# A change to a kernel

A Trainium2 kernel in raw Bass. Each change is traced through the code before it is run; then its result is given, and at the end why.

## The inputs

From the reference program:

~~~python
kernel_name = 'mk_perceiver_d1_seqx_r4_d71b80'
~~~

The reference program's inputs, by name, type and shape:

~~~text
x: float32 [1, 128, 256]
ctx_1024: float32 [1, 12544, 256]
L0_xattn_w_sim: float32 [768]
L0_xattn_b_sim: float32 [1]
L0_xattn_W_qv: float32 [1024, 256]
L0_xattn_b_qv: float32 [256]
L0_attn_Wq: float32 [256, 256]
L0_attn_bq: float32 [256]
L0_attn_Wk: float32 [256, 256]
L0_attn_bk: float32 [256]
L0_attn_Wv: float32 [256, 256]
L0_attn_bv: float32 [256]
L0_attn_Wo: float32 [256, 256]
L0_attn_bo: float32 [256]
L0_ffn_W_r: float32 [256, 256]
L0_ffn_W_k: float32 [256, 256]
L0_ffn_W_v: float32 [256, 256]
L0_ffn_mu_r: float32 [256]
L0_ffn_mu_k: float32 [256]
~~~

## The kernel

This version passes the check below. Parts that the changes do not touch are left out, as marked.

~~~python
from contextlib import ExitStack
import numpy as np
import concourse.bass as bass
from concourse import mybir
P = 128
F32 = mybir.dt.float32
F32R = mybir.dt.float32r
BF16 = mybir.dt.bfloat16
ALU = mybir.AluOpType
ACT = mybir.ActivationFunctionType
AX_X = mybir.AxisListType.X
L = 128
D = 256
DH = D // P
HEADS = 16
HEAD_D = D // HEADS
S = 12544
TILES = 4
CHUNK = TILES * P
FULL = S // CHUNK
LAST_TILES = (S - FULL * CHUNK) // P
CHUNKS = FULL + 1
ITEM = CHUNK * DH
PAIRS = FULL // 2
GROUPS = PAIRS + 1
EXPS = 2 + PAIRS
RING = 10
PAIR_BUFS = 4
TURNED_BUFS = 4
LATE = CHUNKS - 2
EPS = 1e-5
WARM_START, WARM_MAX, WARM_NORM_1, WARM_COPY, WARM_NORM_2, WARM_SHIFT = 9, 6, 2, 2, 8, 4
WARM_Q, WARM_HEADS = 2, 2
FAR_BELOW = 3.0e38
WB_QV = 0
WB_Q = 4 * DH
WB_K = WB_Q + DH
WB_V = WB_K + DH
WB_O = WB_V + DH
WB_FK = WB_O + DH
WB_FR = WB_FK + DH
WB_FV = WB_FR + DH
WB = WB_FV + DH
VC_W1, VC_W2, VC_W3, VC_MUR, VC_MUK = (DH * n for n in range(5))
BR_QV, BR_O, BR_Q, BR_K, BR_V, BR_SIM = (D * n for n in range(6))
BR = 5 * D + 1
C_MASK, C_COS, C_SIN, C_ALL = 0, P, P + D, P + 2 * D
def build(nc, x, keys_in, keys_last_in, rows_in, rows_last_in, weights_in, vec_in, bias_in, const_in, out):
    keys_full = keys_in.rearrange("(k p) n -> k p n", p=P)
    rows_full = rows_in.rearrange("(k p) n -> k p n", p=P)
    def tiles_of(k):
        return LAST_TILES if k == CHUNKS - 1 else TILES
    def width_of(k):
        return tiles_of(k) * P
    def is_native(k):
        return k % 4 == 0
    native_before = [sum(is_native(j) for j in range(k)) for k in range(CHUNKS + 1)]
    split_before = [k - native_before[k] for k in range(CHUNKS + 1)]
    KEY_SPLITS = split_before[CHUNKS]
    def group_of(k):
        return k // 2
    def exp_of(k):
        return k if k < 2 else 2 + (k - 2) // 2
    def exp_columns(e):
        first = e if e < 2 else 2 + 2 * (e - 2)
        last = first if e < 2 else min(first + 1, CHUNKS - 1)
        return first * CHUNK, last * CHUNK + width_of(last)
    with ExitStack() as stack:
        def sb(name, shape, dt=F32):
            return stack.enter_context(nc.sbuf_tensor(name, shape, dt))
        def ps(name, shape, dt=F32):
            return stack.enter_context(nc.psum_tensor(name, shape, dt))
        def sem(name):
            return stack.enter_context(nc.semaphore(name))
# ... lines 75 to 83 left out
        bias = sb("bias", [1, BR])
        x_sb = sb("x_sb", [P, D])
        raw = sb("raw", [P, RING, ITEM])
        pair = sb("pair", [P, PAIR_BUFS, 2, ITEM], F32R)
        neg_scores = sb("neg_scores", [P, S])
        turned_high = sb("turned_high", [P, TURNED_BUFS, CHUNK], F32R)
        turned_low = sb("turned_low", [P, TURNED_BUFS, CHUNK], F32R)
        neg_max = sb("neg_max", [P, GROUPS + 1])
        row_sum = sb("row_sum", [P, EXPS])
        low_part = sb("low_part", [P, D])
        acc = sb("acc", [P, D])
# ... lines 95 to 101 left out
        normed_t = sb("normed_t", [P, 2, DH, P])
# ... lines 103 to 107 left out
        sim_max = sb("sim_max", [P, 1])
# ... lines 109 to 112 left out
        hc_hat_t = sb("hc_hat_t", [P, DH, P])
        total_inv = sb("total_inv", [P, 1])
        hq = sb("hq", [P, D])
        hq_t = sb("hq_t", [P, DH, P])
        h_hq_t = sb("h_hq_t", [P, DH, P])
        x1 = sb("x1", [P, D])
        with_cos = sb("with_cos", [P, 2, D])
        with_sin = sb("with_sin", [P, 2, D])
        rotated = sb("rotated", [P, 2, D])
        v = sb("v", [P, D])
        q_rot_t = sb("q_rot_t", [P, DH, P])
        kv = sb("kv", [P, DH, P])
        heads_t = sb("heads_t", [P, DH, P])
        x2 = sb("x2", [P, D])
        shifted = sb("shifted", [P, DH, P + 1])
        step_t = sb("step_t", [P, DH, P])
        xk_t = sb("xk_t", [P, DH, P])
        xr_t = sb("xr_t", [P, DH, P])
        k_relu = sb("k_relu", [P, DH, P])
        k_act = sb("k_act", [P, DH, P])
        gate = sb("gate", [P, D])
        mixed_out = sb("mixed_out", [P, D])
        x3 = sb("x3", [P, D])
        scores_ps = ps("scores_ps", [P, 3, 2 * CHUNK])
        mixed_ps = ps("mixed_ps", [P, CHUNK])
        side_ps = ps("side_ps", [P, CHUNK])
        banks = [scores_ps[:, g, h * CHUNK:(h + 1) * CHUNK] for g in range(3) for h in range(2)]
        probs_turned_ps = banks[0:TURNED_BUFS]
        late_ps = banks[4][:, 0:D]
        batt_ps = banks[5]
        hw1_ps = side_ps[:, D:D + 1]
        hcq_ps = side_ps[:, 0:D]
        turn_ps = banks[0][:, 0:D].rearrange("p (a l) -> p a l", a=DH)
        tail_idle_ps = banks[1]
# ... lines 147 to 159 left out
        w_qv_loaded = sem("w_qv_loaded")
# ... lines 161 to 180 left out
        high_done = sem("high_done")
        pool_high_done = sem("pool_high_done")
        low_done = sem("low_done")
        pair_used = sem("pair_used")
        native_done = sem("native_done")
        max_done = sem("max_done")
        exp_done = sem("exp_done")
        probs_turned_done = sem("probs_turned_done")
        probs_high_done = sem("probs_high_done")
        probs_low_done = sem("probs_low_done")
# ... lines 191 to 193 left out
        hw1_done = sem("hw1_done")
        sim_max_done = sem("sim_max_done")
# ... lines 196 to 201 left out
        hc_hat_done = sem("hc_hat_done")
# ... lines 203 to 235 left out
        block = stack.enter_context(nc.Block())
        def slot(item):
            return item % RING
        def loads(item):
            return 16 * (item // RING + 1)
        def keys_part(buf, k, a):
            return buf[:, a * width_of(k):(a + 1) * width_of(k)]
        def rows_tile(buf, t):
            return buf[:, t * D:(t + 1) * D]
        @block.sync
        def _(sp):
            def wait_for_slot(item):
                before = item - RING
                if before < 0:
                    return
                if before >= CHUNKS:
                    sp.wait_ge(low_done, KEY_SPLITS + before - CHUNKS + 1)
                elif is_native(before):
                    sp.wait_ge(native_done, native_before[before] + 1)
                else:
                    sp.wait_ge(low_done, split_before[before] + 1)
            sp.dma_start(x_sb[:, :], x).then_inc(x_loaded, 16)
            for k in range(CHUNKS):
                wait_for_slot(k)
                src = keys_full[k] if k < FULL else keys_last_in
                sp.dma_start(raw[:, slot(k), 0:width_of(k) * DH], src).then_inc(loaded[slot(k)], 16)
            blocks_in = weights_in.rearrange("p (b n) -> p b n", b=WB)
            for k in range(CHUNKS):
                item = CHUNKS + k
                wait_for_slot(item)
                src = rows_full[k] if k < FULL else rows_last_in
                sp.dma_start(raw[:, slot(item), 0:tiles_of(k) * D], src).then_inc(loaded[slot(item)], 16)
                if k == 5:
                    sp.dma_start(w[:, 0:WB_Q, :], blocks_in[:, 0:WB_Q, :]).then_inc(w_qv_loaded, 16)
                if k == 12:
                    sp.dma_start(w[:, WB_Q:WB, :], blocks_in[:, WB_Q:WB, :]).then_inc(w_loaded, 16)
                    sp.dma_start(const[:, :], const_in).then_inc(const_loaded, 16)
            sp.wait_ge(x3_done, DH)
            sp.dma_start(out, x3[:, :]).then_inc(out_stored, 16)
            sp.wait_ge(out_stored, 16)
        @block.gpsimd
        def _(pool):
            nc.gpsimd.memset(minus_half[:, :], -0.5).then_inc(minus_half_set, 1)
            nc.gpsimd.memset(ident[:, :], 0.0).then_inc(ident_zeroed, 1)
            pool.wait_ge(ident_zeroed, 1)
            nc.gpsimd.affine_select(out=ident[:, :], in_=ident[:, :], compare_op=ALU.not_equal, fill=1.0, base=0,
                                    pattern=[[-1, P]], channel_multiplier=1).then_inc(ident_done, 1)
            nc.gpsimd.memset(shifted[:, :, 0:1], 0.0).then_inc(shift_zeroed, 1)
            pool.wait_ge(minus_half_set, 1)
            def power(n):
                pool.wait_ge(var_done, n + 1)
                nc.gpsimd.tensor_tensor(out=ln_rstd[:, n:n + 1], in0=ln_var[:, n:n + 1], in1=minus_half[:, :],
                                        op=ALU.pow).then_inc(rstd_done, 1)
            power(0)
            for k in range(FULL):
                item, use = CHUNKS + k, KEY_SPLITS + k
                pool.wait_ge(loaded[slot(item)], loads(item))
                pool.wait_ge(pair_used, use - PAIR_BUFS + 1)
                nc.gpsimd.tensor_copy(out=pair[:, use % PAIR_BUFS, 0, 2 * D:4 * D], in_=raw[:, slot(item), 2 * D:4 * D])\
                    .then_inc(pool_high_done, 1)
            power(1)
            power(2)
        @block.scalar
        def _(act):
            act.wait_ge(minus_half_set, 1)
            nc.scalar.activation(warm[:, :], minus_half[:, :], ACT.Exp)
            act.dma_start(vec[:, :], vec_in).then_inc(vec_loaded, 16)
            act.dma_start(bias[:, :], bias_in).then_inc(bias_loaded, 16)
            def take_high(item, use, columns):
                act.wait_ge(loaded[slot(item)], loads(item))
                if use >= PAIR_BUFS:
                    act.wait_ge(pair_used, use - PAIR_BUFS + 1)
                nc.scalar.activation(pair[:, use % PAIR_BUFS, 0, 0:columns], raw[:, slot(item), 0:columns], ACT.Copy)\
                    .then_inc(high_done, 1)
            def keys_high(k):
                take_high(k, split_before[k], width_of(k) * DH)
            def rows_high(k):
                take_high(CHUNKS + k, KEY_SPLITS + k, 2 * D)
            def exps(e):
                first, last = exp_columns(e)
                nc.scalar.activation(neg_scores[:, first:last], neg_scores[:, first:last], ACT.Exp,
                                     bias=neg_max[:, GROUPS:GROUPS + 1], scale=-1.0,
                                     accum_out=row_sum[:, e:e + 1]).then_inc(exp_done, 1)
            def probs_high(k):
                act.wait_ge(probs_turned_done, k + 1)
                if k >= TURNED_BUFS:
                    act.wait_ge(pair_used, KEY_SPLITS + k - TURNED_BUFS + 1)
                nc.scalar.activation(turned_high[:, k % TURNED_BUFS, 0:width_of(k)],
                                     probs_turned_ps[k % TURNED_BUFS][:, 0:width_of(k)], ACT.Copy)\
                    .then_inc(probs_high_done, 1)
            keys_high(1)
            act.wait_ge(q_done, 1)
            nc.scalar.activation(q_high[:, :, :], q_t[:, :, :], ACT.Copy).then_inc(q_high_done, 1)
            nc.scalar.activation(normed_t[:, 0, :, :], side_ps[:, 0:D].rearrange("p (a l) -> p a l", a=DH),
                                 ACT.Copy).then_inc(normed_t_done, 1)
            for k in range(2, CHUNKS):
                if not is_native(k):
                    keys_high(k)
            rows_high(0)
            rows_high(1)
            act.wait_ge(max_done, GROUPS + 1)
            exps(0)
            exps(1)
            probs_high(0)
            exps(2)
            probs_high(1)
            rows_high(2)
            rows_high(3)
            for k in range(2, CHUNKS):
                if k % 2 == 0 and k + 2 < CHUNKS:
                    exps(exp_of(k + 2))
                probs_high(k)
                if k == 4:
                    act.wait_ge(batt_max_done, 1)
                    nc.scalar.activation(batt[:, :], sim_max[:, :], ACT.Exp, bias=batt_neg_max[:, :])\
                        .then_inc(batt_done, 1)
                if k == 8:
                    act.wait_ge(hc_bar_scaled, 1)
                    for a in range(DH):
                        nc.scalar.activation(hc_hat_t[:, a, :], normed_t[:, 0, a, :], ACT.Identity,
                                             scale=hc_bar[:, a:a + 1]).then_inc(hc_hat_done, 1)
                if k + 2 < CHUNKS:
                    rows_high(k + 2)
            act.wait_ge(pair_used, KEY_SPLITS + LATE)
            act.wait_ge(total_inv_done, 1)
            nc.scalar.activation(low_part[:, :], mixed_ps[:, D:2 * D], ACT.Copy, scale=total_inv[:, :])\
                .then_inc(low_part_done, 1)
            nc.scalar.activation(sigmoid_warm[:, :], minus_half[:, :], ACT.Sigmoid)
            act.wait_ge(hq_turned, 1)
            nc.scalar.activation(hq_t[:, :, :], turn_ps, ACT.Copy).then_inc(hq_t_done, 1)
            act.wait_ge(normed_done, 2)
            nc.scalar.activation(x1[:, :], hcq_ps, ACT.Copy).then_inc(x1_done, 1)
            act.wait_ge(normed_turned, 2)
            nc.scalar.activation(normed_t[:, 1, :, :], turn_ps, ACT.Copy).then_inc(normed_t_done, 1)
            act.wait_ge(v_projected, 1)
            nc.scalar.activation(v[:, :], v_ps, ACT.Copy).then_inc(v_done, 1)
            act.wait_ge(q_rot_turned, 1)
            nc.scalar.activation(q_rot_t[:, :, :], turn_ps, ACT.Copy).then_inc(q_rot_t_done, 1)
            act.wait_ge(heads_done, 1)
            nc.scalar.activation(heads_t[:, :, :], heads_ps, ACT.Copy).then_inc(heads_copied, 1)
            act.wait_ge(normed_done, 3)
            nc.scalar.activation(x2[:, :], x2_ps, ACT.Copy).then_inc(x2_done, 1)
            act.wait_ge(shift_zeroed, 1)
            act.wait_ge(normed_turned, 3)
            for a in range(DH):
                nc.scalar.activation(shifted[:, a, 1:P + 1], turn_ps[:, a, :], ACT.Copy).then_inc(shifted_done, 1)
            for b in range(DH):
                act.wait_ge(k_projected, b + 1)
                nc.scalar.activation(k_relu[:, b, :], k_t_ps[b], ACT.Relu).then_inc(k_relu_done, 1)
            act.wait_ge(r_projected, 1)
            nc.scalar.activation(gate[:, :], r_ps, ACT.Sigmoid).then_inc(gate_done, 1)
        @block.vector
        def _(dve):
            def layer_norm(n, source):
                nc.vector.bn_stats(ln_six[:, n, :], source).then_inc(stats_done, 1)
                dve.wait_ge(stats_done, n + 1)
                nc.vector.bn_aggr(ln_mv[:, n, :], ln_six[:, n, :]).then_inc(mv_done, 1)
                dve.wait_ge(mv_done, n + 1)
                nc.vector.tensor_scalar_add(ln_var[:, n:n + 1], ln_mv[:, n, 1:2], EPS).then_inc(var_done, 1)
                dve.wait_ge(rstd_done, n + 1)
                nc.vector.tensor_scalar(normed[:, n, :], source, ln_mv[:, n, 0:1], ln_rstd[:, n:n + 1],
                                        ALU.subtract, ALU.mult).then_inc(normed_done, 1)
            def take_low(item, use, columns):
                dve.wait_ge(high_done, use + 1)
                nc.vector.tensor_tensor(out=pair[:, use % PAIR_BUFS, 1, 0:columns], in0=raw[:, slot(item), 0:columns],
                                        in1=pair[:, use % PAIR_BUFS, 0, 0:columns].bitcast(F32), op=ALU.subtract)\
                    .then_inc(low_done, 1)
            def keys_low(k):
                take_low(k, split_before[k], width_of(k) * DH)
            def rows_low(k):
                if k < FULL:
                    dve.wait_ge(pool_high_done, k + 1)
                take_low(CHUNKS + k, KEY_SPLITS + k, tiles_of(k) * D)
            def running_max(g):
                last = min(2 * g + 1, CHUNKS - 1)
                first_col, last_col = 2 * g * CHUNK, last * CHUNK + width_of(last)
                if is_native(last):
                    dve.wait_ge(native_done, native_before[last + 1])
                else:
                    dve.wait_ge(pair_used, split_before[last + 1])
                dve.wait_ge(max_done, g + 1)
                nc.vector.tensor_scalar(neg_scores[:, first_col:last_col], scores_ps[:, g % 3, 0:last_col - first_col],
                                        -1.0, neg_max[:, g:g + 1], ALU.mult, ALU.min,
                                        accum_out=neg_max[:, g + 1:g + 2]).then_inc(max_done, 1)
            def probs_low(k):
                dve.wait_ge(probs_high_done, k + 1)
                nc.vector.tensor_tensor(out=turned_low[:, k % TURNED_BUFS, 0:width_of(k)],
                                        in0=probs_turned_ps[k % TURNED_BUFS][:, 0:width_of(k)],
                                        in1=turned_high[:, k % TURNED_BUFS, 0:width_of(k)].bitcast(F32),
                                        op=ALU.subtract).then_inc(probs_low_done, 1)
            nc.vector.memset(idle[:, :], 0.0).then_inc(idle_zeroed, 1)
            nc.vector.memset(neg_max[:, 0:1], FAR_BELOW).then_inc(max_done, 1)
            nc.vector.memset(ones[:, :], 1.0).then_inc(ones_set, 1)
            dve.wait_ge(x_loaded, 16)
# ... lines 430 to 438 left out
            nc.vector.tensor_tensor(out=q_low[:, :, :], in0=q_t[:, :, :], in1=q_high[:, :, :].bitcast(F32),
                                    op=ALU.subtract).then_inc(q_low_done, 1)
            keys_low(1)
            for g in range(GROUPS):
                for k in (2 * g + 2, 2 * g + 3):
                    if k < CHUNKS and not is_native(k):
                        keys_low(k)
                running_max(g)
            dve.wait_ge(hw1_done, 1)
            dve.wait_ge(max_done, GROUPS + 1)
            nc.vector.tensor_tensor(out=sim_max[:, :], in0=hw1_ps, in1=neg_max[:, GROUPS:GROUPS + 1],
                                    op=ALU.subtract).then_inc(sim_max_done, 1)
            rows_low(0)
            rows_low(1)
            probs_low(0)
            probs_low(1)
            rows_low(2)
            rows_low(3)
            for k in range(2, CHUNKS):
                if k == 3:
                    dve.wait_ge(sim_max_spread, 1)
                    nc.vector.tensor_reduce(batt_neg_max[:, :], batt_ps[:, 0:P], axis=AX_X, op=ALU.max,
                                            negate=True).then_inc(batt_max_done, 1)
                if k == 7:
                    dve.wait_ge(hc_bar_done, 1)
# ... lines 464 to 467 left out
                if k == CHUNKS - 2:
                    dve.wait_ge(exp_done, EXPS)
                    nc.vector.tensor_reduce(total[:, :], row_sum[:, :], axis=AX_X, op=ALU.add).then_inc(total_done, 1)
                    dve.wait_ge(total_done, 1)
                    nc.vector.reciprocal(total_inv[:, :], total[:, :]).then_inc(total_inv_done, 1)
                probs_low(k)
                if k + 2 < CHUNKS:
                    rows_low(k + 2)
            dve.wait_ge(total_inv_done, 1)
            dve.wait_ge(low_part_done, 1)
            nc.vector.scalar_tensor_tensor(acc[:, :], mixed_ps[:, 0:D], total_inv[:, :], low_part[:, :],
                                           ALU.mult, ALU.add).then_inc(acc_done, 1)
            dve.wait_ge(acc_done, 1)
            dve.wait_ge(pair_used, KEY_SPLITS + CHUNKS)
            nc.vector.scalar_tensor_tensor(hq[:, :], late_ps, total_inv[:, :], acc[:, :],
                                           ALU.mult, ALU.add).then_inc(hq_done, 1)
            dve.wait_ge(hq_t_done, 1)
            nc.vector.tensor_tensor(out=h_hq_t[:, :, :], in0=normed_t[:, 0, :, :], in1=hq_t[:, :, :],
                                    op=ALU.mult).then_inc(h_hq_done, 1)
            dve.wait_ge(hcq_done, 1)
            layer_norm(1, hcq_ps)
# ... lines 489 to 510 left out
            for mixed_t, col, done in ((xk_t, VC_MUK, xk_done), (xr_t, VC_MUR, xr_done)):
                for a in range(DH):
                    dve.wait_ge(step_done, a + 1)
                    nc.vector.scalar_tensor_tensor(mixed_t[:, a, :], step_t[:, a, :], vec[:, col + a:col + a + 1],
                                                   shifted[:, a, 0:P], ALU.mult, ALU.add).then_inc(done, 1)
            for b in range(DH):
                dve.wait_ge(k_relu_done, b + 1)
# ... lines 518 to 520 left out
            for c in range(DH):
                dve.wait_ge(mix_done, c + 1)
                nc.vector.tensor_tensor(out=mixed_out[:, c * P:(c + 1) * P], in0=mix_ps[c],
                                        in1=gate[:, c * P:(c + 1) * P], op=ALU.mult).then_inc(mixed_out_done, 1)
            dve.wait_ge(x2_done, 1)
            for c in range(DH):
# ... lines 527 to 530 left out
        def _(pe):
            def keep_warm(n, where):
                for _ in range(n):
                    nc.tensor.matmul(where, idle[:, 0:P], idle[:, :], start=True, stop=True)
            def turn_square(source):
                for a in range(DH):
                    last = nc.tensor.transpose(turn_ps[:, a, :], source[:, a * P:(a + 1) * P], ident[:, :])
                return last
            def add_bias(out_ps, col, start=True):
                nc.tensor.matmul(out_ps, ones[0:1, :], bias[0:1, col:col + D], start=start, stop=False)
            def scores(k):
                width = width_of(k)
                at = (k % 2) * CHUNK
                out_ps = scores_ps[:, group_of(k) % 3, at:at + width]
                if group_of(k) >= 3 and k % 2 == 0:
                    pe.wait_ge(max_done, group_of(k) - 3 + 2)
                if is_native(k):
                    pe.wait_ge(loaded[slot(k)], loads(k))
                    for a in range(DH):
                        last = nc.tensor.matmul(out_ps, q_t[:, a, :], keys_part(raw[:, slot(k), :], k, a),
                                                start=(a == 0), stop=(a == DH - 1))
                    last.then_inc(native_done, 1)
                    return
                use = split_before[k]
                high, low = pair[:, use % PAIR_BUFS, 0, :], pair[:, use % PAIR_BUFS, 1, :]
                pe.wait_ge(high_done, use + 1)
                for a in range(DH):
                    nc.tensor.matmul(out_ps, q_high[:, a, :], keys_part(high, k, a), start=(a == 0), stop=False)
                for a in range(DH):
                    nc.tensor.matmul(out_ps, q_low[:, a, :], keys_part(high, k, a), start=False, stop=False)
                pe.wait_ge(low_done, use + 1)
                for a in range(DH):
                    last = nc.tensor.matmul(out_ps, q_high[:, a, :], keys_part(low, k, a), start=False,
                                            stop=(a == DH - 1))
                last.then_inc(pair_used, 1)
            def turn_probs(k):
                pe.wait_ge(exp_done, exp_of(k) + 1)
                if k >= TURNED_BUFS:
                    pe.wait_ge(probs_low_done, k - TURNED_BUFS + 1)
                for t in range(tiles_of(k)):
                    col = k * CHUNK + t * P
                    last = nc.tensor.transpose(probs_turned_ps[k % TURNED_BUFS][:, t * P:(t + 1) * P],
                                               neg_scores[:, col:col + P], ident[:, :])
                last.then_inc(probs_turned_done, 1)
            def mix(k):
                use = KEY_SPLITS + k
                both = pair[:, use % PAIR_BUFS, :, :]
                high = pair[:, use % PAIR_BUFS, 0, :]
                low = pair[:, use % PAIR_BUFS, 1, :]
                pe.wait_ge(low_done, use + 1)
                pe.wait_ge(probs_low_done, k + 1)
                for t in range(tiles_of(k)):
                    probs_high = turned_high[:, k % TURNED_BUFS, t * P:(t + 1) * P]
                    probs_low = turned_low[:, k % TURNED_BUFS, t * P:(t + 1) * P]
                    end = t == tiles_of(k) - 1
                    if k < LATE:
                        nc.tensor.matmul(mixed_ps[:, :].rearrange("p (h d) -> p h d", h=2), probs_high,
                                         both[:, :, t * D:(t + 1) * D], start=(k == 0 and t == 0), stop=False)
                        last = nc.tensor.matmul(mixed_ps[:, 0:D], probs_low, rows_tile(high, t), start=False,
                                                stop=(k == LATE - 1 and end))
                    else:
                        nc.tensor.matmul(late_ps, probs_high, rows_tile(high, t), start=(k == LATE and t == 0),
                                         stop=False)
                        nc.tensor.matmul(late_ps, probs_high, rows_tile(low, t), start=False, stop=False)
                        last = nc.tensor.matmul(late_ps, probs_low, rows_tile(high, t), start=False,
                                                stop=(k == CHUNKS - 1 and end))
                last.then_inc(pair_used, 1)
            def features(kind, source, halves=range(DH), start=False, stop=False):
                for a in halves:
                    last = nc.tensor.matmul(hcq_ps, source[:, a, :], w[:, WB_QV + kind * DH + a, :],
                                            start=start and a == 0, stop=stop and a == DH - 1)
                return last
# ... lines 603 to 616 left out
            pe.wait_ge(vec_loaded, 16)
            pe.wait_ge(bias_loaded, 16)
            pe.wait_ge(normed_t_done, 1)
            for a in range(DH):
                nc.tensor.matmul(hw1_ps, normed_t[:, 0, a, :], vec[:, VC_W1 + a:VC_W1 + a + 1],
                                 start=(a == 0), stop=False)
            nc.tensor.matmul(hw1_ps, ones[0:1, :], bias[0:1, BR_SIM:BR_SIM + 1],
                             start=False, stop=True).then_inc(hw1_done, 1)
            keep_warm(WARM_MAX, mixed_ps[:, :])
            turn_probs(0)
            turn_probs(1)
            mix(0)
            turn_probs(2)
            turn_probs(3)
            mix(1)
            for k in range(2, CHUNKS):
                if k + 2 < CHUNKS:
                    turn_probs(k + 2)
                if k == 2:
                    pe.wait_ge(sim_max_done, 1)
                    nc.tensor.matmul(batt_ps[:, 0:P], sim_max[:, 0:1].to_broadcast([P, P]), ident[:, :],
                                     start=True, stop=True).then_inc(sim_max_spread, 1)
                if k == 6:
                    pe.wait_ge(batt_done, 1)
# ... lines 641 to 643 left out
                    nc.tensor.matmul(batt_ps[:, DH:DH + 1], ones[:, :], batt[:, :], start=True, stop=True)\
                        .then_inc(hc_bar_done, 1)
                if k == 10:
                    pe.wait_ge(w_qv_loaded, 16)
                    features(0, normed_t[:, 0, :, :], start=True)
                    add_bias(hcq_ps, BR_QV, start=False)
                    nc.tensor.matmul(hcq_ps, ident[:, :], x_sb[:, :], start=False, stop=False)
                    pe.wait_ge(hc_hat_done, DH)
                    features(3, hc_hat_t)
                mix(k)
            pe.wait_ge(hq_done, 1)
            turn_square(hq).then_inc(hq_turned, 1)
            pe.wait_ge(hq_t_done, 1)
            features(1, hq_t)
            pe.wait_ge(h_hq_done, 1)
            features(2, h_hq_t, stop=True).then_inc(hcq_done, 1)
            for out_ps, col in ((q_ps, BR_Q), (k_ps, BR_K), (v_ps, BR_V), (x2_ps, BR_O)):
                add_bias(out_ps, col)
# ... lines 662 to 716 left out
def constants():
    c = np.zeros((P, C_ALL), np.float32)
    head = np.arange(P) // HEAD_D
    c[:, C_MASK:C_MASK + P] = (head[:, None] == head[None, :]) * np.float32(HEAD_D ** -0.5)
    power = np.arange(0, HEAD_D, 2).astype(np.float64)
    freqs = np.where(power < 10, 10000.0 ** -power, 0.0).astype(np.float32)
    angles = np.arange(L, dtype=np.float32)[:, None] * freqs[None, :]
    cos, sin = np.cos(angles), np.sin(angles)
    c[:, C_COS:C_COS + D] = np.tile(np.repeat(cos, 2, axis=1), (1, HEADS))
    c[:, C_SIN:C_SIN + D] = np.tile(np.stack([-sin, sin], axis=-1).reshape(L, HEAD_D), (1, HEADS))
    return c
def kernel(**inputs):
# ... lines 729 to 731 left out
    def blocks(m):
        return [m[i:i + P] for i in range(0, m.shape[0], P)]
# ... lines 734 to 738 left out
    at = FULL * CHUNK
# ... lines 740 to 753 left out
    args = [nc.dram_tensor(name, value.shape, F32, kind="ExternalInput").ap() for name, value in arrays.items()]
    out = nc.dram_tensor("out_dram", (L, D), F32, kind="ExternalOutput").ap()
# ... lines 756 to 759 left out
~~~

## The check

Each version is built for the chip and then run in the instruction-level simulator with its race detector on. The run must end, and the outputs must be finite and agree with the reference within bounds. A version can fail by a data race, a semaphore race, a deadlock, NaN or inf, wrong values, a read of memory that it has not written, or a refusal by the build. The simulator fills memory that was never written with NaN and refuses most reads of bytes that still belong to an earlier tile.

## Change 1, to the kernel above

~~~diff
--- before.py
+++ after.py
@@ -22,14 +22,12 @@
 CHUNKS = FULL + 1
 ITEM = CHUNK * DH
 PAIRS = FULL // 2
-GROUPS = PAIRS + 1
-EXPS = 2 + PAIRS
-RING = 10
-PAIR_BUFS = 4
+RING = 8
+PAIR_BUFS = 6
 TURNED_BUFS = 4
 LATE = CHUNKS - 2
 EPS = 1e-5
-WARM_START, WARM_MAX, WARM_NORM_1, WARM_COPY, WARM_NORM_2, WARM_SHIFT = 9, 6, 2, 2, 8, 4
+WARM_START, WARM_NORM_1, WARM_COPY, WARM_NORM_2, WARM_SHIFT = 9, 2, 2, 8, 4
 WARM_Q, WARM_HEADS = 2, 2
 FAR_BELOW = 3.0e38
 WB_QV = 0
@@ -53,18 +51,26 @@
     def width_of(k):
         return tiles_of(k) * P
     def is_native(k):
-        return k % 4 == 0
+        return k % 8 == 0
     native_before = [sum(is_native(j) for j in range(k)) for k in range(CHUNKS + 1)]
     split_before = [k - native_before[k] for k in range(CHUNKS + 1)]
+    split_chunks = [k for k in range(CHUNKS) if not is_native(k)]
     KEY_SPLITS = split_before[CHUNKS]
-    def group_of(k):
-        return k // 2
-    def exp_of(k):
-        return k if k < 2 else 2 + (k - 2) // 2
-    def exp_columns(e):
-        first = e if e < 2 else 2 + 2 * (e - 2)
-        last = first if e < 2 else min(first + 1, CHUNKS - 1)
-        return first * CHUNK, last * CHUNK + width_of(last)
+    USES = KEY_SPLITS + CHUNKS
+    pool_low_uses = [split_before[k] for k in range(CHUNKS) if k % 4 == 3] + [KEY_SPLITS, KEY_SPLITS + 1]
+    pool_lows_before = [sum(u < use for u in pool_low_uses) for use in range(USES + 1)]
+    dve_lows_before = [use - pool_lows_before[use] for use in range(USES + 1)]
+    WHOLE_HIGHS = 3
+    evictions = [(k, k + 1) for k in range(0, CHUNKS - 3, 2)] + [(k,) for k in range(CHUNKS - 3, CHUNKS)]
+    EVICTIONS = len(evictions)
+    eviction_of = {k: e for e, chunks in enumerate(evictions) for k in chunks}
+    exp_columns = [(0, CHUNK // 2), (CHUNK // 2, CHUNK), (CHUNK, 2 * CHUNK)] \
+        + [(k * CHUNK, min((k + 2) * CHUNK, S)) for k in range(2, CHUNKS, 2)]
+    EXPS = len(exp_columns)
+    parts = [(0, 0, 2), (0, 2, 4)] + [(k, 0, tiles_of(k)) for k in range(1, CHUNKS)]
+    part_exp = [0, 1, 2] + [3 + (k - 2) // 2 for k in range(2, CHUNKS)]
+    def parts_of(k):
+        return [p for p, part in enumerate(parts) if part[0] == k]
     with ExitStack() as stack:
         def sb(name, shape, dt=F32):
             return stack.enter_context(nc.sbuf_tensor(name, shape, dt))
@@ -88,7 +94,7 @@
         neg_scores = sb("neg_scores", [P, S])
         turned_high = sb("turned_high", [P, TURNED_BUFS, CHUNK], F32R)
         turned_low = sb("turned_low", [P, TURNED_BUFS, CHUNK], F32R)
-        neg_max = sb("neg_max", [P, GROUPS + 1])
+        neg_max = sb("neg_max", [P, EVICTIONS + 1])
         row_sum = sb("row_sum", [P, EXPS])
         low_part = sb("low_part", [P, D])
         acc = sb("acc", [P, D])
@@ -116,8 +122,10 @@
         hq_t = sb("hq_t", [P, DH, P])
         h_hq_t = sb("h_hq_t", [P, DH, P])
         x1 = sb("x1", [P, D])
-        with_cos = sb("with_cos", [P, 2, D])
-        with_sin = sb("with_sin", [P, 2, D])
+        def over_scores(at, a, n):
+            return neg_scores[:, at:at + a * n].rearrange("p (a n) -> p a n", a=a)
+        with_cos = over_scores(0, 2, D)
+        with_sin = over_scores(2 * D, 2, D)
         rotated = sb("rotated", [P, 2, D])
         v = sb("v", [P, D])
         q_rot_t = sb("q_rot_t", [P, DH, P])
@@ -125,11 +133,11 @@
         heads_t = sb("heads_t", [P, DH, P])
         x2 = sb("x2", [P, D])
         shifted = sb("shifted", [P, DH, P + 1])
-        step_t = sb("step_t", [P, DH, P])
-        xk_t = sb("xk_t", [P, DH, P])
-        xr_t = sb("xr_t", [P, DH, P])
-        k_relu = sb("k_relu", [P, DH, P])
-        k_act = sb("k_act", [P, DH, P])
+        step_t = over_scores(4 * D, DH, P)
+        xk_t = over_scores(5 * D, DH, P)
+        xr_t = over_scores(6 * D, DH, P)
+        k_relu = over_scores(7 * D, DH, P)
+        k_act = over_scores(8 * D, DH, P)
         gate = sb("gate", [P, D])
         mixed_out = sb("mixed_out", [P, D])
         x3 = sb("x3", [P, D])
@@ -140,7 +148,7 @@
         probs_turned_ps = banks[0:TURNED_BUFS]
         late_ps = banks[4][:, 0:D]
         batt_ps = banks[5]
-        hw1_ps = side_ps[:, D:D + 1]
+        hw1_ps = banks[3][:, 0:1]
         hcq_ps = side_ps[:, 0:D]
         turn_ps = banks[0][:, 0:D].rearrange("p (a l) -> p a l", a=DH)
         tail_idle_ps = banks[1]
@@ -181,6 +189,7 @@
         high_done = sem("high_done")
         pool_high_done = sem("pool_high_done")
         low_done = sem("low_done")
+        pool_low_done = sem("pool_low_done")
         pair_used = sem("pair_used")
         native_done = sem("native_done")
         max_done = sem("max_done")
@@ -242,6 +251,11 @@
             return buf[:, a * width_of(k):(a + 1) * width_of(k)]
         def rows_tile(buf, t):
             return buf[:, t * D:(t + 1) * D]
+        def wait_for_low(engine, use):
+            if use in pool_low_uses:
+                engine.wait_ge(pool_low_done, pool_lows_before[use] + 1)
+            else:
+                engine.wait_ge(low_done, dve_lows_before[use] + 1)
         @block.sync
         def _(sp):
             def wait_for_slot(item):
@@ -249,11 +263,11 @@
                 if before < 0:
                     return
                 if before >= CHUNKS:
-                    sp.wait_ge(low_done, KEY_SPLITS + before - CHUNKS + 1)
+                    wait_for_low(sp, KEY_SPLITS + before - CHUNKS)
                 elif is_native(before):
                     sp.wait_ge(native_done, native_before[before] + 1)
                 else:
-                    sp.wait_ge(low_done, split_before[before] + 1)
+                    wait_for_low(sp, split_before[before])
             sp.dma_start(x_sb[:, :], x).then_inc(x_loaded, 16)
             for k in range(CHUNKS):
                 wait_for_slot(k)
@@ -265,7 +279,7 @@
                 wait_for_slot(item)
                 src = rows_full[k] if k < FULL else rows_last_in
                 sp.dma_start(raw[:, slot(item), 0:tiles_of(k) * D], src).then_inc(loaded[slot(item)], 16)
-                if k == 5:
+                if k == 1:
                     sp.dma_start(w[:, 0:WB_Q, :], blocks_in[:, 0:WB_Q, :]).then_inc(w_qv_loaded, 16)
                 if k == 12:
                     sp.dma_start(w[:, WB_Q:WB, :], blocks_in[:, WB_Q:WB, :]).then_inc(w_loaded, 16)
@@ -287,7 +301,13 @@
                 nc.gpsimd.tensor_tensor(out=ln_rstd[:, n:n + 1], in0=ln_var[:, n:n + 1], in1=minus_half[:, :],
                                         op=ALU.pow).then_inc(rstd_done, 1)
             power(0)
-            for k in range(FULL):
+            for use in pool_low_uses:
+                item = CHUNKS + use - KEY_SPLITS if use >= KEY_SPLITS else split_chunks[use]
+                pool.wait_ge(high_done, use + 1)
+                nc.gpsimd.tensor_tensor(out=pair[:, use % PAIR_BUFS, 1, :], in0=raw[:, slot(item), :],
+                                        in1=pair[:, use % PAIR_BUFS, 0, :].bitcast(F32), op=ALU.subtract)\
+                    .then_inc(pool_low_done, 1)
+            for k in range(WHOLE_HIGHS, FULL):
                 item, use = CHUNKS + k, KEY_SPLITS + k
                 pool.wait_ge(loaded[slot(item)], loads(item))
                 pool.wait_ge(pair_used, use - PAIR_BUFS + 1)
@@ -310,18 +330,19 @@
             def keys_high(k):
                 take_high(k, split_before[k], width_of(k) * DH)
             def rows_high(k):
-                take_high(CHUNKS + k, KEY_SPLITS + k, 2 * D)
+                take_high(CHUNKS + k, KEY_SPLITS + k, ITEM if k < WHOLE_HIGHS else 2 * D)
             def exps(e):
-                first, last = exp_columns(e)
+                first, last = exp_columns[e]
                 nc.scalar.activation(neg_scores[:, first:last], neg_scores[:, first:last], ACT.Exp,
-                                     bias=neg_max[:, GROUPS:GROUPS + 1], scale=-1.0,
+                                     bias=neg_max[:, EVICTIONS:EVICTIONS + 1], scale=-1.0,
                                      accum_out=row_sum[:, e:e + 1]).then_inc(exp_done, 1)
-            def probs_high(k):
-                act.wait_ge(probs_turned_done, k + 1)
+            def probs_high(p):
+                k, first, last = parts[p]
+                act.wait_ge(probs_turned_done, p + 1)
                 if k >= TURNED_BUFS:
                     act.wait_ge(pair_used, KEY_SPLITS + k - TURNED_BUFS + 1)
-                nc.scalar.activation(turned_high[:, k % TURNED_BUFS, 0:width_of(k)],
-                                     probs_turned_ps[k % TURNED_BUFS][:, 0:width_of(k)], ACT.Copy)\
+                nc.scalar.activation(turned_high[:, k % TURNED_BUFS, first * P:last * P],
+                                     probs_turned_ps[p % TURNED_BUFS][:, first * P:last * P], ACT.Copy)\
                     .then_inc(probs_high_done, 1)
             keys_high(1)
             act.wait_ge(q_done, 1)
@@ -331,20 +352,21 @@
             for k in range(2, CHUNKS):
                 if not is_native(k):
                     keys_high(k)
-            rows_high(0)
-            rows_high(1)
-            act.wait_ge(max_done, GROUPS + 1)
+            for k in range(WHOLE_HIGHS):
+                rows_high(k)
+            act.wait_ge(max_done, EVICTIONS + 1)
             exps(0)
             exps(1)
             probs_high(0)
             exps(2)
             probs_high(1)
-            rows_high(2)
+            exps(3)
+            probs_high(2)
             rows_high(3)
             for k in range(2, CHUNKS):
                 if k % 2 == 0 and k + 2 < CHUNKS:
-                    exps(exp_of(k + 2))
-                probs_high(k)
+                    exps(part_exp[k + 3])
+                probs_high(k + 1)
                 if k == 4:
                     act.wait_ge(batt_max_done, 1)
                     nc.scalar.activation(batt[:, :], sim_max[:, :], ACT.Exp, bias=batt_neg_max[:, :])\
@@ -403,25 +425,28 @@
             def keys_low(k):
                 take_low(k, split_before[k], width_of(k) * DH)
             def rows_low(k):
-                if k < FULL:
-                    dve.wait_ge(pool_high_done, k + 1)
+                if WHOLE_HIGHS <= k < FULL:
+                    dve.wait_ge(pool_high_done, k - WHOLE_HIGHS + 1)
                 take_low(CHUNKS + k, KEY_SPLITS + k, tiles_of(k) * D)
-            def running_max(g):
-                last = min(2 * g + 1, CHUNKS - 1)
-                first_col, last_col = 2 * g * CHUNK, last * CHUNK + width_of(last)
+            def running_max(e):
+                first, last = evictions[e][0], evictions[e][-1]
+                first_col, last_col = first * CHUNK, last * CHUNK + width_of(last)
+                scores_at = first % 2 * CHUNK
                 if is_native(last):
                     dve.wait_ge(native_done, native_before[last + 1])
                 else:
                     dve.wait_ge(pair_used, split_before[last + 1])
-                dve.wait_ge(max_done, g + 1)
-                nc.vector.tensor_scalar(neg_scores[:, first_col:last_col], scores_ps[:, g % 3, 0:last_col - first_col],
-                                        -1.0, neg_max[:, g:g + 1], ALU.mult, ALU.min,
-                                        accum_out=neg_max[:, g + 1:g + 2]).then_inc(max_done, 1)
-            def probs_low(k):
-                dve.wait_ge(probs_high_done, k + 1)
-                nc.vector.tensor_tensor(out=turned_low[:, k % TURNED_BUFS, 0:width_of(k)],
-                                        in0=probs_turned_ps[k % TURNED_BUFS][:, 0:width_of(k)],
-                                        in1=turned_high[:, k % TURNED_BUFS, 0:width_of(k)].bitcast(F32),
+                dve.wait_ge(max_done, e + 1)
+                nc.vector.tensor_scalar(neg_scores[:, first_col:last_col],
+                                        scores_ps[:, first // 2 % 3, scores_at:scores_at + last_col - first_col],
+                                        -1.0, neg_max[:, e:e + 1], ALU.mult, ALU.min,
+                                        accum_out=neg_max[:, e + 1:e + 2]).then_inc(max_done, 1)
+            def probs_low(p):
+                k, first, last = parts[p]
+                dve.wait_ge(probs_high_done, p + 1)
+                nc.vector.tensor_tensor(out=turned_low[:, k % TURNED_BUFS, first * P:last * P],
+                                        in0=probs_turned_ps[p % TURNED_BUFS][:, first * P:last * P],
+                                        in1=turned_high[:, k % TURNED_BUFS, first * P:last * P].bitcast(F32),
                                         op=ALU.subtract).then_inc(probs_low_done, 1)
             nc.vector.memset(idle[:, :], 0.0).then_inc(idle_zeroed, 1)
             nc.vector.memset(neg_max[:, 0:1], FAR_BELOW).then_inc(max_done, 1)
@@ -439,20 +464,19 @@
             nc.vector.tensor_tensor(out=q_low[:, :, :], in0=q_t[:, :, :], in1=q_high[:, :, :].bitcast(F32),
                                     op=ALU.subtract).then_inc(q_low_done, 1)
             keys_low(1)
-            for g in range(GROUPS):
-                for k in (2 * g + 2, 2 * g + 3):
-                    if k < CHUNKS and not is_native(k):
-                        keys_low(k)
-                running_max(g)
-            dve.wait_ge(hw1_done, 1)
-            dve.wait_ge(max_done, GROUPS + 1)
-            nc.vector.tensor_tensor(out=sim_max[:, :], in0=hw1_ps, in1=neg_max[:, GROUPS:GROUPS + 1],
-                                    op=ALU.subtract).then_inc(sim_max_done, 1)
-            rows_low(0)
-            rows_low(1)
+            for e, chunks in enumerate(evictions):
+                for k in chunks:
+                    if k + 2 < CHUNKS and not is_native(k + 2) and split_before[k + 2] not in pool_low_uses:
+                        keys_low(k + 2)
+                running_max(e)
+            rows_low(2)
             probs_low(0)
             probs_low(1)
-            rows_low(2)
+            dve.wait_ge(hw1_done, 1)
+            dve.wait_ge(max_done, EVICTIONS + 1)
+            nc.vector.tensor_tensor(out=sim_max[:, :], in0=hw1_ps, in1=neg_max[:, EVICTIONS:EVICTIONS + 1],
+                                    op=ALU.subtract).then_inc(sim_max_done, 1)
+            probs_low(2)
             rows_low(3)
             for k in range(2, CHUNKS):
                 if k == 3:
@@ -470,7 +494,7 @@
                     nc.vector.tensor_reduce(total[:, :], row_sum[:, :], axis=AX_X, op=ALU.add).then_inc(total_done, 1)
                     dve.wait_ge(total_done, 1)
                     nc.vector.reciprocal(total_inv[:, :], total[:, :]).then_inc(total_inv_done, 1)
-                probs_low(k)
+                probs_low(k + 1)
                 if k + 2 < CHUNKS:
                     rows_low(k + 2)
             dve.wait_ge(total_inv_done, 1)
@@ -541,9 +565,9 @@
             def scores(k):
                 width = width_of(k)
                 at = (k % 2) * CHUNK
-                out_ps = scores_ps[:, group_of(k) % 3, at:at + width]
-                if group_of(k) >= 3 and k % 2 == 0:
-                    pe.wait_ge(max_done, group_of(k) - 3 + 2)
+                out_ps = scores_ps[:, k // 2 % 3, at:at + width]
+                if k >= 6:
+                    pe.wait_ge(max_done, eviction_of[k - 6] + 2)
                 if is_native(k):
                     pe.wait_ge(loaded[slot(k)], loads(k))
                     for a in range(DH):
@@ -558,18 +582,19 @@
                     nc.tensor.matmul(out_ps, q_high[:, a, :], keys_part(high, k, a), start=(a == 0), stop=False)
                 for a in range(DH):
                     nc.tensor.matmul(out_ps, q_low[:, a, :], keys_part(high, k, a), start=False, stop=False)
-                pe.wait_ge(low_done, use + 1)
+                wait_for_low(pe, use)
                 for a in range(DH):
                     last = nc.tensor.matmul(out_ps, q_high[:, a, :], keys_part(low, k, a), start=False,
                                             stop=(a == DH - 1))
                 last.then_inc(pair_used, 1)
-            def turn_probs(k):
-                pe.wait_ge(exp_done, exp_of(k) + 1)
-                if k >= TURNED_BUFS:
-                    pe.wait_ge(probs_low_done, k - TURNED_BUFS + 1)
-                for t in range(tiles_of(k)):
+            def turn_probs(p):
+                k, first, last_tile = parts[p]
+                pe.wait_ge(exp_done, part_exp[p] + 1)
+                if p >= TURNED_BUFS:
+                    pe.wait_ge(probs_low_done, p - TURNED_BUFS + 1)
+                for t in range(first, last_tile):
                     col = k * CHUNK + t * P
-                    last = nc.tensor.transpose(probs_turned_ps[k % TURNED_BUFS][:, t * P:(t + 1) * P],
+                    last = nc.tensor.transpose(probs_turned_ps[p % TURNED_BUFS][:, t * P:(t + 1) * P],
                                                neg_scores[:, col:col + P], ident[:, :])
                 last.then_inc(probs_turned_done, 1)
             def mix(k):
@@ -577,9 +602,11 @@
                 both = pair[:, use % PAIR_BUFS, :, :]
                 high = pair[:, use % PAIR_BUFS, 0, :]
                 low = pair[:, use % PAIR_BUFS, 1, :]
-                pe.wait_ge(low_done, use + 1)
-                pe.wait_ge(probs_low_done, k + 1)
+                wait_for_low(pe, use)
+                part_ends = {parts[p][1]: p + 1 for p in parts_of(k)}
                 for t in range(tiles_of(k)):
+                    if t in part_ends:
+                        pe.wait_ge(probs_low_done, part_ends[t])
                     probs_high = turned_high[:, k % TURNED_BUFS, t * P:(t + 1) * P]
                     probs_low = turned_low[:, k % TURNED_BUFS, t * P:(t + 1) * P]
                     end = t == tiles_of(k) - 1
@@ -617,21 +644,26 @@
             pe.wait_ge(vec_loaded, 16)
             pe.wait_ge(bias_loaded, 16)
             pe.wait_ge(normed_t_done, 1)
+            pe.wait_ge(max_done, eviction_of[21] + 2)
             for a in range(DH):
                 nc.tensor.matmul(hw1_ps, normed_t[:, 0, a, :], vec[:, VC_W1 + a:VC_W1 + a + 1],
                                  start=(a == 0), stop=False)
             nc.tensor.matmul(hw1_ps, ones[0:1, :], bias[0:1, BR_SIM:BR_SIM + 1],
                              start=False, stop=True).then_inc(hw1_done, 1)
-            keep_warm(WARM_MAX, mixed_ps[:, :])
+            add_bias(hcq_ps, BR_QV)
             turn_probs(0)
             turn_probs(1)
+            pe.wait_ge(w_qv_loaded, 16)
+            features(0, normed_t[:, 0, :, :])
+            turn_probs(2)
             mix(0)
-            turn_probs(2)
+            pe.wait_ge(sim_max_done, 1)
             turn_probs(3)
+            turn_probs(4)
             mix(1)
             for k in range(2, CHUNKS):
                 if k + 2 < CHUNKS:
-                    turn_probs(k + 2)
+                    turn_probs(k + 3)
                 if k == 2:
                     pe.wait_ge(sim_max_done, 1)
                     nc.tensor.matmul(batt_ps[:, 0:P], sim_max[:, 0:1].to_broadcast([P, P]), ident[:, :],
@@ -644,15 +676,13 @@
                     nc.tensor.matmul(batt_ps[:, DH:DH + 1], ones[:, :], batt[:, :], start=True, stop=True)\
                         .then_inc(hc_bar_done, 1)
                 if k == 10:
-                    pe.wait_ge(w_qv_loaded, 16)
-                    features(0, normed_t[:, 0, :, :], start=True)
-                    add_bias(hcq_ps, BR_QV, start=False)
                     nc.tensor.matmul(hcq_ps, ident[:, :], x_sb[:, :], start=False, stop=False)
-                    pe.wait_ge(hc_hat_done, DH)
-                    features(3, hc_hat_t)
                 mix(k)
+            pe.wait_ge(hc_hat_done, DH)
+            features(3, hc_hat_t, halves=[0])
             pe.wait_ge(hq_done, 1)
             turn_square(hq).then_inc(hq_turned, 1)
+            features(3, hc_hat_t, halves=[1])
             pe.wait_ge(hq_t_done, 1)
             features(1, hq_t)
             pe.wait_ge(h_hq_done, 1)
~~~

### Trace

1. Hunks in order.
- Constants: RING 10→8, PAIR_BUFS 4→6; GROUPS, EXPS, WARM_MAX go.
- `is_native` becomes k%8; new tables `pool_low_uses`, `dve_lows_before`, `evictions`, `exp_columns`, `parts`, `part_exp`.
- `neg_max` width EVICTIONS+1.
- `with_cos`, `with_sin`, `step_t` … `k_act` alias `neg_scores` columns 0..2304.
- `hw1_ps` moves to `banks[3]`.
- New semaphore `pool_low_done`; helper `wait_for_low`, used by SP and PE.
- `w_qv` load moves to k==1.
- Pool computes some low halves; its high copies start at k=3.
- ACT: whole highs for rows 0..2; exps and probs indexed by part.
- DVE: `rows_low`, `running_max`, `probs_low` and their order; `take_low` is unchanged.
- PE: `scores`, `turn_probs`, `mix` waits; the `hcq_ps` group is reordered.

2. Numbers. FULL=24, CHUNKS=25, LAST_TILES=2. Native chunks: 0, 8, 16, 24, so KEY_SPLITS=21 and USES=46. `split_before` for k=3,7,11,15,19,23 is 2,6,9,13,16,20, so `pool_low_uses`=[2,6,9,13,16,20,21,22]. `evictions`: 11 pairs (0,1)..(20,21), then (22),(23),(24); EVICTIONS=14. `exp_columns`: 3+12=15. `parts`: 26.

3. Space. `raw` loses 2×4 KiB, `pair` gains 2×8 KiB, and the aliases free 2×2 KiB+5×1 KiB=9 KiB. The net change is −1 KiB per partition.

4. Low counts. Does every use get exactly one low? DVE keys: `keys_low(1)`, then k+2 for k in 0..22, skipping native and pool chunks: 21−6=15 uses. DVE rows: 2, 3, then 4..24: 23 uses. Pool: 8. Total 46. DVE issues uses in increasing order, so `dve_lows_before[use]+1` is the count at that use: use 3 (k=4) has uses 0,1 before it and needs 3; use 23 needs 23−8+1=16, the first after 15 key lows. Pool order equals list order. `high_done` is still incremented once per use by ACT in order 0..45.

5. Pool low operands. `raw[:, slot(item), :]` spans 1024 columns; all pool items are full chunks (keys ≤23, rows 0,1). Highs for uses 21,22 are whole (`ITEM if k < WHOLE_HIGHS`). All operands are SBUF. Output dtype is F32R, the dtype of the Pool `tensor_copy` output too; whether the builder accepts it for a Pool `tensor_tensor`, the Trainium skill does not say. Write-after-read on the low half: `high_done ≥ use+1` follows ACT's wait `pair_used ≥ use−5`, so use−6 is consumed. Raw slot reuse: SP's `wait_for_low` waits on the engine that reads the slot last.

6. Rows with k≥3. Pool copies high columns 512..1024 and increments `pool_high_done` from k=3; DVE waits `k−3+1`. Row 24 has 512 columns, all from ACT. SP's reuse waits for the DVE low, which follows both high readers.

7. Key phase, deadlock? DVE at e issues lows for chunks 2e+2, 2e+3, then `running_max(e)`. At e=9: low 21 (use 18; k=20 is use 17). High of use 18 needs `pair_used ≥ 13`, chunk 14. The load of chunk 21 needs the low of chunk 13, earlier. PE `scores(k)` waits `max_done ≥ eviction_of[k−6]+2`: k=6 needs 2 (memset plus e=0); k=24 needs eviction 9. At e=10 DVE issues low 22, k=23 is Pool's. Row highs, uses 21..23, need `pair_used` 16..18 and slots of items 17..19, all key events. No cycle.

8. Banks in the key phase. Chunk k sits in bank 2·(k//2%3)+k%2: 21→3 (k//2=10, 10%3=1), 22→4, 23→5, 24→0. `running_max(11)` reads bank 4 while PE may write bank 5; `scores_at` for 23 is 512, correct. `hw1_ps` in bank 3 is written after `max_done ≥ eviction_of[21]+2`=12, the eviction of chunks 20,21. The call site of `scores` is in left-out lines 603 to 616. Bank 3 is read by DVE for `sim_max`; `turn_probs(3)` writes bank 3 after the added `pe.wait_ge(sim_max_done, 1)`. ACT meanwhile reads banks 0..2 only. `turn_probs(0)` into bank 0 follows `exp_done ≥ 1`, hence `max_done ≥ 15`, after chunk 24's eviction.

9. `hcq_ps` group in `side_ps`. `add_bias(hcq_ps, BR_QV)` has start=True by default and follows `normed_t_done ≥ 1`, which is ACT's read of `side_ps[:, 0:D]`. It writes all 128 partitions (`ones[0:1, :]` gives M=128). With `hw1_ps` gone from the bank, no printed start clears it later. `features(0)` follows `w_qv_loaded`; `features(3, halves=[0])` and `[1]` both have start=False and follow `hc_hat_done`; stop stays on `features(2)`. The sum has the same terms. `mixed_ps` still starts at k==0, t==0, so dropping `keep_warm` removes no wait and no needed write. `ones_set` is covered wherever the hw1 bias matmul just before it is covered. The `w_qv` load at k==1 follows the slot wait for item 26 (low of chunk 18): reachable.

10. Start of the probs phase. ACT: exp0, exp1, ph0, exp2, ph1, exp3, ph2, rows_high(3). DVE: rows_low(2), pl0, pl1, sim_max, pl2, rows_low(3). PE: tp0, tp1, features, tp2, mix(0), tp3, tp4, mix(1). mix(0): `part_ends`={0:1, 2:2}; tile 0 waits pl0, tile 2 waits pl1; low use 21 waits Pool count 7. `rows_high(3)` is use 24, needs `pair_used ≥ 19` and item 28's slot (chunk 20 low). tp3 needs `exp_done ≥ 4`, tp4 (`part_exp[4]`=3) likewise plus pl0. mix(1) waits `probs_low_done ≥ 3`. Each wait has its increment issued ahead of any blocking dependency.

11. Loop. PE at k issues tp(k+3), part of chunk k+2, needing `exp_done ≥ part_exp+1` and pl(k−1). k=2: `part_exp[5]`=4; ACT issues exps(4) at its k=2, after `rows_high(3)`. k=3: `part_exp[6]`=4, done. k=22: tp(25), exps(14), columns 12288..12544. ACT ph(k+1) for chunk k waits `pair_used ≥ 21+k−3`, mix(k−4), the prior user of `turned_*[k%4]`; pl follows ph. PSUM bank p%4 reuse waits pl(p−4), itself after ph(p−4). `rows_high(k+2)` needs mix(k−4); load of item 25+j needs DVE low of row j−8. `rows_low(24)` at k=22; `exp_done ≥ 15` at k=23 is reachable. Tail waits `KEY_SPLITS+LATE`=44 and 46 match `pair_used`.

12. Aliases over `neg_scores`. Last readers of columns 0..2304 are PE transposes of parts 0..5 and the exps. The writers sit in the tail: DVE's come after `pair_used ≥ 46`, and `k_relu` on ACT after `hq_turned`, both incremented by later PE instructions; the Trainium skill, TensorE: Matmul & The Clock Gate, states matmuls complete in program order. The ranges are disjoint: 0–512, 512–1024, then 256 each. Writers of `with_cos`, `with_sin`, `step_t`, `k_act` are in left-out lines. `turn_square(hq)` into bank 0 follows `hq_done`, after every pl.

13. Weighing. No count mismatch, cycle or unordered access turned up. The riskiest new access is `hw1_ps` sharing bank 3 with chunk 21's scores and part 3's transposes, closed by `max_done ≥ eviction_of[21]+2` and `sim_max_done`. The remaining risk is the Pool subtract with F32R output. The forecast is a pass.

Verdict before the run: it passes the check (chance of passing: 77 in 100).

### Result

The version passed the check.

## Why change 1 passed

A near version failed with a data race:

~~~text
PsumBankConflict: PSUM bank conflict (core 0): Activation READ(scores_ps) and the earlier PE WRITE(scores_ps) both use PSUM bank 0, partitions 0-31, and nothing orders them: the earlier instruction is PE instruction #153 and engine Activation is only synchronized with PE instructions through #151.
Prior Instruction I-1029 :  PE Matmult out=[dt.float32@scores_ps_set+384:[[3072, 128], [1, 128]]] in=[dt.float32@ident_set:[[128, 128], [1, 128]], dt.float32@neg_scores_set+384:[[12544, 128], [1, 128]]] start_tensor_calc=True stop_tensor_calc=True is_transpose=True tile_size=(128, 128) tile_position=(0, 0)  update:S[probs_turned_done]++1
[cut]
~~~

From that version to this one (the hunks that bear on the fault; one other is left out):

~~~diff
--- before.py
+++ after.py
@@ -344,5 +343,5 @@
                     act.wait_ge(pair_used, KEY_SPLITS + k - TURNED_BUFS + 1)
                 nc.scalar.activation(turned_high[:, k % TURNED_BUFS, first * P:last * P],
-                                     probs_turned_ps[k % TURNED_BUFS][:, first * P:last * P], ACT.Copy)\
+                                     probs_turned_ps[p % TURNED_BUFS][:, first * P:last * P], ACT.Copy)\
                     .then_inc(probs_high_done, 1)
             keys_high(1)
@@ -447,5 +446,5 @@
                 dve.wait_ge(probs_high_done, p + 1)
                 nc.vector.tensor_tensor(out=turned_low[:, k % TURNED_BUFS, first * P:last * P],
-                                        in0=probs_turned_ps[k % TURNED_BUFS][:, first * P:last * P],
+                                        in0=probs_turned_ps[p % TURNED_BUFS][:, first * P:last * P],
                                         in1=turned_high[:, k % TURNED_BUFS, first * P:last * P].bitcast(F32),
                                         op=ALU.subtract).then_inc(probs_low_done, 1)
@@ -592,9 +591,9 @@
                 k, first, last_tile = parts[p]
                 pe.wait_ge(exp_done, part_exp[p] + 1)
-                if k >= TURNED_BUFS:
-                    pe.wait_ge(probs_low_done, parts_through[k - TURNED_BUFS])
+                if p >= TURNED_BUFS:
+                    pe.wait_ge(probs_low_done, p - TURNED_BUFS + 1)
                 for t in range(first, last_tile):
                     col = k * CHUNK + t * P
-                    last = nc.tensor.transpose(probs_turned_ps[k % TURNED_BUFS][:, t * P:(t + 1) * P],
+                    last = nc.tensor.transpose(probs_turned_ps[p % TURNED_BUFS][:, t * P:(t + 1) * P],
                                                neg_scores[:, col:col + P], ident[:, :])
                 last.then_inc(probs_turned_done, 1)
@@ -659,6 +658,6 @@
             turn_probs(2)
             mix(0)
+            pe.wait_ge(sim_max_done, 1)
             turn_probs(3)
-            pe.wait_ge(sim_max_done, 1)
             turn_probs(4)
             mix(1)
~~~

The most fragile place is the split of chunk 0 into two parts, `(0, 0, 2)` and `(0, 2, 4)`. The Trainium skill, PSUM — Partial Sum Buffer, states the deciding rule: two engines on one bank × quadrant at once collide even at disjoint columns, so the guard goes by bank.

The near version indexed `probs_turned_ps[k % TURNED_BUFS]`, so parts 0 and 1, both with k=0, shared bank 0. I-1029 writes `scores_ps_set+384` from `neg_scores_set+384`: tile 3 of chunk 0, the last transpose of `turn_probs(1)`, carrying `probs_turned_done`++. The message does not name the Activation reader. It is likely `probs_high(0)`, which waits only `probs_turned_done ≥ 1`. That covers part 0's two transposes (through #151) but not part 1's two, the second being #153. Before the change each chunk was one unit, so `probs_turned_done ≥ k + 1` covered every transpose into its bank.

The passing version indexes `probs_turned_ps[p % TURNED_BUFS]` in `turn_probs`, `probs_high` and `probs_low`: part 0 takes bank 0, part 1 bank 1. Reuse waits `probs_low_done ≥ p - TURNED_BUFS + 1`, which follows both readers of part p−4. Bank 3 now goes to part 3 rather than part 4, so `pe.wait_ge(sim_max_done, 1)` moved ahead of `turn_probs(3)` to protect `hw1_ps`. A chip run of either version: not run.

The trace in hindsight. One clause is false: step 11 says the load of item 25+j needs the DVE low of row j−8, but for j=8 and 9 the lows of rows 0 and 1 (uses 21 and 22) are Pool's, and SP waits on `pool_low_done`. The verdict does not depend on it. Steps 8 and 11 decided it: `sim_max_done` ahead of `turn_probs(3)`, and reuse of bank p%4 behind `probs_low(p−4)`. The trace ran the p-indexed banks but never asked whether parts 0 and 1 share one, and step 13 ranked `hw1_ps` as riskiest, while the near version broke on the split chunk. The pass settles step 5's doubt for the build and simulator: the Pool `tensor_tensor` with F32R output is accepted. Steps 8 (call site of `scores`), 9 (`ones_set`, any start in unprinted matmuls into `side_ps`) and 12 (writers of `with_cos`, `with_sin`, `step_t`, `k_act`) rested on left-out lines.

To carry over. When a change splits one PSUM producer-consumer unit into parts with separate semaphore counts, compute the bank of each part: if two parts share a bank × quadrant and nothing orders them, the reader of the first collides with the PE writes of the second even at disjoint columns. After re-indexing banks, recheck which part first reaches a bank that another tensor occupies and where its wait stands.
